# Shorter hand-overs between the three rounds: reordered tail of the first round, separate PSUM banks for the last tiles, and earlier finish steps in the later rounds

A Trainium2 kernel in raw Bass, reviewed for correctness before it was run.

## The reference

~~~python
import numpy as np
import jax
import jax.numpy as jnp
def _softmax(x, axis=-1):
    return jax.nn.softmax(x, axis=axis)
def _gelu(x):
    return jax.nn.gelu(x, approximate=True)
def _silu(x):
    return jax.nn.silu(x)
def _sigmoid(x):
    return jax.nn.sigmoid(x)
def _layernorm(x, axis=-1, eps=1e-05):
    m = jnp.mean(x, axis=axis, keepdims=True)
    v = jnp.var(x, axis=axis, keepdims=True)
    return (x - m) / jnp.sqrt(v + eps)
def _scatter_add(tgt, idx, src, axis=0):
    return tgt.at[idx].add(src)
def _segment_sum(src, seg, n):
    return jax.ops.segment_sum(src, seg, n)
kernel_name = 'mk_gnn_preln_d2_gnn_r8_32d1f5'
def setup_inputs(seed: int=0):
    np.random.seed(seed)
    _w = jnp.asarray
    def _rec_inputs():
        import jax
        import jax.numpy as jnp
        _gk = jax.random.key(seed)
        x = -0.0006008 + 1.001 * jax.random.normal(jax.random.fold_in(_gk, 1), (12500, 128), jnp.float32)
        src = jax.random.randint(jax.random.fold_in(_gk, 2), (200000,), 0, 12500, jnp.int32)
        dst = jax.random.randint(jax.random.fold_in(_gk, 3), (200000,), 0, 12500, jnp.int32)
        _o = jnp.argsort(dst, stable=True)
        src = src[_o]
        dst = dst[_o]
        edge_type_4 = jax.random.randint(jax.random.fold_in(_gk, 12), (200000,), 0, 4, jnp.int32)
        edge_weight = jax.random.uniform(jax.random.fold_in(_gk, 13), (200000,), jnp.float32, 0.0, 0.999996)
        return (x, src, dst, edge_type_4, edge_weight)
    x, src, dst, edge_type_4, edge_weight = _rec_inputs()
    def _L0_gnn_setup():
        import jax, jax.numpy as jnp
        import numpy as np
        NUM_RELATIONS = 4
        N_NODES = 2500
        N_EDGES = 40000
        F_IN = 128
        HID = 128
        EMB = 128
        def _rgcn_conv(x, src, dst, edge_type, edge_weight, W, root, bias):
            xj = x[src]
            m = jnp.zeros((xj.shape[0], W.shape[2]), dtype=x.dtype)
            for r in range(W.shape[0]):
                mask = (edge_type == r).astype(x.dtype)[:, None]
                m = m + mask * (xj @ W[r])
            m = m * edge_weight[:, None]
            out = jax.ops.segment_sum(m, dst, num_segments=x.shape[0])
            return out + x @ root + bias
        key = jax.random.key(seed)
        ks = jax.random.split(key, 10)
        return {'x': jax.random.normal(ks[0], (N_NODES, F_IN), dtype=jnp.float32), 'edge_index': jax.random.randint(ks[1], (2, N_EDGES), 0, N_NODES, dtype=jnp.int64 if jax.config.jax_enable_x64 else jnp.int32).astype(jnp.int32), 'edge_type': jax.random.randint(ks[2], (N_EDGES,), 0, NUM_RELATIONS).astype(jnp.int32), 'edge_weight': jax.random.uniform(ks[3], (N_EDGES,), dtype=jnp.float32), 'W1': jax.random.normal(ks[4], (NUM_RELATIONS, F_IN, HID), dtype=jnp.float32) * 0.05, 'root1': jax.random.normal(ks[5], (F_IN, HID), dtype=jnp.float32) * 0.05, 'b1': jax.random.normal(ks[6], (HID,), dtype=jnp.float32) * 0.05, 'W2': jax.random.normal(ks[7], (NUM_RELATIONS, HID, EMB), dtype=jnp.float32) * 0.05, 'root2': jax.random.normal(ks[8], (HID, EMB), dtype=jnp.float32) * 0.05, 'b2': jax.random.normal(ks[9], (EMB,), dtype=jnp.float32) * 0.05}
    _L0_gnn_all = _L0_gnn_setup()
    _L0_gnn_in = {k: v for k, v in _L0_gnn_all.items() if k in ('W1', 'root1', 'b1', 'W2', 'root2', 'b2')}
    del _L0_gnn_all
    def _L1_gnn_setup():
        import jax, jax.numpy as jnp
        import numpy as np
        N_NODES = 12500
        N_EDGES = 80000
        DIM = 128
        key = jax.random.key(seed)
        k1, k2, k3, k4, k5 = jax.random.split(key, 5)
        x = jax.random.normal(k1, (N_NODES, DIM), dtype=jnp.float32)
        edge_index = jax.random.randint(k2, (2, N_EDGES), 0, N_NODES, dtype=jnp.int64)
        edge_weight = jax.random.uniform(k3, (N_EDGES,), dtype=jnp.float32)
        W = jax.random.normal(k4, (DIM, DIM), dtype=jnp.float32) * (1.0 / np.sqrt(DIM))
        b = jax.random.normal(k5, (DIM,), dtype=jnp.float32) * 0.01
        return {'x': x, 'edge_index': edge_index, 'edge_weight': edge_weight, 'W': W, 'b': b}
    _L1_gnn_all = _L1_gnn_setup()
    _L1_gnn_in = {k: v for k, v in _L1_gnn_all.items() if k in ('W', 'b')}
    del _L1_gnn_all
    return {'x': x, 'src': src, 'dst': dst, 'edge_type_4': edge_type_4, 'edge_weight': edge_weight, 'L0_gnn_W1': _L0_gnn_in['W1'], 'L0_gnn_root1': _L0_gnn_in['root1'], 'L0_gnn_b1': _L0_gnn_in['b1'], 'L0_gnn_W2': _L0_gnn_in['W2'], 'L0_gnn_root2': _L0_gnn_in['root2'], 'L0_gnn_b2': _L0_gnn_in['b2'], 'L1_gnn_W': _L1_gnn_in['W'], 'L1_gnn_b': _L1_gnn_in['b']}
def reference(x, src, dst, edge_type_4, edge_weight, L0_gnn_W1, L0_gnn_root1, L0_gnn_b1, L0_gnn_W2, L0_gnn_root2, L0_gnn_b2, L1_gnn_W, L1_gnn_b):
    import jax
    import jax.numpy as jnp
    def _L0_gnn_ref(x, edge_index, edge_type, edge_weight, W1, root1, b1, W2, root2, b2):
        import jax, jax.numpy as jnp
        import numpy as np
        NUM_RELATIONS = 4
        N_NODES = 2500
        N_EDGES = 40000
        F_IN = 128
        HID = 128
        EMB = 128
        def _rgcn_conv(x, src, dst, edge_type, edge_weight, W, root, bias):
            xj = x[src]
            m = jnp.zeros((xj.shape[0], W.shape[2]), dtype=x.dtype)
            for r in range(W.shape[0]):
                mask = (edge_type == r).astype(x.dtype)[:, None]
                m = m + mask * (xj @ W[r])
            m = m * edge_weight[:, None]
            out = jax.ops.segment_sum(m, dst, num_segments=x.shape[0])
            return out + x @ root + bias
        src, dst = (edge_index[0], edge_index[1])
        ew = (edge_weight - edge_weight.min()) / (edge_weight.max() - edge_weight.min() + 1e-08)
        h = jax.nn.relu(_rgcn_conv(x, src, dst, edge_type, ew, W1, root1, b1))
        h = _rgcn_conv(h, src, dst, edge_type, ew, W2, root2, b2)
        return h
    def _L1_gnn_ref(x, edge_index, edge_weight, W, b):
        import jax, jax.numpy as jnp
        import numpy as np
        N_NODES = 12500
        N_EDGES = 80000
        DIM = 128
        row, col = (edge_index[0], edge_index[1])
        msgs = edge_weight[:, None] * x[row]
        agg = jax.ops.segment_sum(msgs, col, num_segments=x.shape[0])
        return agg @ W.T + b
    edge_index = jnp.stack([src, dst])
    h = jnp.maximum(_layernorm(x, axis=-1), 0.0)
    x = x + _L0_gnn_ref(h, edge_index, edge_type_4, edge_weight, L0_gnn_W1, L0_gnn_root1, L0_gnn_b1, L0_gnn_W2, L0_gnn_root2, L0_gnn_b2)
    h = jnp.maximum(_layernorm(x, axis=-1), 0.0)
    x = x + _L1_gnn_ref(h, edge_index, edge_weight, L1_gnn_W, L1_gnn_b)
    return x
_drawn_inputs = setup_inputs
def setup_inputs(seed=0):
    import zlib
    import numpy as np
    out = dict(_drawn_inputs(seed))
    spreads = {}
    factors = {'L1_gnn_b': 29.348}
    for name, (base, spread) in spreads.items():
        noise = np.random.default_rng([zlib.crc32(name.encode()), seed]).standard_normal(out[name].shape)
        drawn = base * np.exp(spread * noise) if base else spread * noise
        out[name] = jnp.asarray(drawn.astype(out[name].dtype))
    for name, factor in factors.items():
        out[name] = (out[name] * factor).astype(out[name].dtype)
    return out
~~~

## The kernel before

This version passed the check below.

Parts that the change does not touch are left out, as marked.

~~~python
import concourse.bass as bass
from concourse import mybir
from contextlib import ExitStack
P = 128
CG = 4
UG = 4
UC = CG * UG
RING = 4
NSLOT = RING * UC
W = 48
XR = 4
BT = 7
EARLY = 6
LN_EPS = 1e-5
RANGE_EPS = 1e-8
def build(nc, x, src, dst, etype, weight, W1, root1, b1, W2, root2, b2, W3, b3, out):
    fp32, bf16, i32 = mybir.dt.float32, mybir.dt.bfloat16, mybir.dt.int32
    ALU, ACT, AX = mybir.AluOpType, mybir.ActivationFunctionType, mybir.AxisListType.X
    REDUCE_MAX = bass.bass_isa.ReduceOp.max
    N, D = x.shape
    E = src.shape[0]
    R = W1.shape[0]
    RD = R * D
    NT = -(-N // P)
    last_rows = N - (NT - 1) * P
    ACC = max(NT * P, N + W)
    C = -(-E // P)
    tail_edges = E - (C - 1) * P
    NG = -(-C // CG)
    NU = -(-NG // UG)
    NI = -(-NU // RING)
    last_units = NU - (NI - 1) * RING
    last_chunks = C - (NU - 1) * UC
    CT = -(-C // P)
    MB = -(-CT // 4)
    RW = R * W
    NB = NT // BT
    RAW = RING * UG
    WIN = max(2 * UC * RW, 4 * CT * P)
    full = (CT - 1) * P
    rest = C - full - 1
    LIST_LOADS = (CT > 1) + (rest > 0) + 1 + (tail_edges < P)
# ... lines 43 to 45 left out
    table0 = nc.dram_tensor("table0", (N, D), fp32, kind="Internal").ap()
    table1 = nc.dram_tensor("table1", (NT * P, RD), fp32, kind="Internal").ap()
    table2 = nc.dram_tensor("table2", (NT * P, 2 * D), fp32, kind="Internal").ap()
    gathered = (table0, table1.rearrange("n (r d) -> (n r) d", d=D), table2.rearrange("n (a d) -> (n a) d", d=D))
    ctx = ExitStack()
    with ctx:
        def sb(name, shape, dt=fp32):
            return ctx.enter_context(nc.sbuf_tensor(name, shape, dt))
        def sem(name):
            return ctx.enter_context(nc.semaphore(name))
# ... lines 56 to 92 left out
        extm, extb = sb("extm", [5, 1]), sb("extb", [5, P])
        wscale = sb("wscale", [P, 1])
        small = sb("small", [1, 4])
        flag = sb("flag", [1, 1], i32)
        gtmp = sb("gtmp", [P, 6])
        bank = [ctx.enter_context(nc.psum_tensor(f"bank{k}", [P, 512], fp32)) for k in range(8)]
        list_ps, first_ps, base_ps, w3_ps, ext_ps, extg_ps = bank[4:8], bank[3], bank[0], bank[5], bank[6], bank[7]
        half_ps, mix_ps, wide_ps, own0_ps, turn_ps = bank[0:4], bank[4], bank[5], bank[6], bank[7]
        own_ps = turn_ps[:, P:2 * P]
        agg_ps, fin_ps = bank[0:4], bank[4:6]
        HC = UC // 2
        iota_ps = bank[6][:, 0:W]
        match_ps = bank[6][:, 64:64 + HC * W].rearrange("p (c w) -> p c w", w=W)
        s_first, s_first_f, s_first_t = sem("s_first"), sem("s_first_f"), sem("s_first_t")
        s_list = [sem(f"s_list{k}") for k in range(4)]
        s_weights = sem("s_weights")
        s_const, s_const_d = sem("s_const"), sem("s_const_d")
        s_cast_a, s_cast_d = sem("s_cast_a"), sem("s_cast_d")
        s_turned = sem("s_turned")
# ... lines 112 to 133 left out
        s_gs, s_gwindow, s_gagg, s_gagg_sb, s_gmix, s_gacc = (
            sem(n) for n in ("s_gs", "s_gwindow", "s_gagg", "s_gagg_sb", "s_gmix", "s_gacc"))
        def wait(eng, s, v):
            if isinstance(v, int) and v <= 0:
                return
            eng.wait_ge(s, v)
        def hold(eng, at=None):
            if not isinstance(at, int):
                eng.sem_inc(s_hold)
        def first(b, n):
            return isinstance(b, int) and b < n
        def units(unit, first_unit=0):
            for u in range(first_unit, NU):
                unit(u // RING, u % RING)
        def fours(eng, tile):
# ... lines 149 to 153 left out
            for v in range(NT % XR):
                tile(NT // XR * XR + v, v, NT // XR)
        def groups_of(u):
            return range(UG) if not isinstance(u, int) else range(min(UG, NG - u * UG))
        def chunks_of(u):
            return UC if not isinstance(u, int) else min(UC, C - u * UC)
        def group_chunks(u, q):
            return CG if not isinstance(u, int) else min(CG, C - (u * UG + q) * CG)
        def columns(t, n=1):
            return acc[:, bass.ds(t * P, n * P)]
        def row_base(r, slot):
            v, k = divmod(slot, UC)
            last = v < last_units - 1 or (v == last_units - 1 and k < last_chunks)
            return 16 * r * (NI - 1 + last)
        def pairs_of(s):
            return len(range(s, NT // 2, 2))
        def stored_by(r, s, n):
            return 16 * ((0, NT // 2, NT // 2 + pairs_of(s))[r] + n)
        def loaded_by(t, n):
            return 16 * (n + 1 + (isinstance(t, int) and t >= NT - 2))
        def x_loads(s):
            return 16 * (pairs_of(s) + ((NT // 2 - 1) % 2 == s))
        def block(b):
            return acc[:, b * BT * P:(b + 1) * BT * P].rearrange("p (t d) -> p t d", d=D)
        def block_parts(b):
            if b < NB - 1:
                return [(0, BT, P)]
            return [(0, BT - 1, P), (BT - 1, BT, last_rows)]
        ZB = EARLY
        TURNS = (1, 2, 0, 3)
        TABLED = [16 * sum(len(block_parts(b)) for b in bs) for bs in (range(ZB), range(ZB, NB))]
        def x_blocks(b):
# ... lines 186 to 188 left out
        def _(eng):
# ... lines 190 to 243 left out
            for t in range(NT):
                eng.wait_ge(s_fin_a, t + 1)
                eng.dma_start(table1[t * P:(t + 1) * P, :], st[:, t % 2, :]).then_inc(s_stored[t % 2], 16)
                if t % 2 == 1 and t - 1 + XR < NT:
                    eng.wait_ge(s_own, t + 1)
                    load_pair(x_rows, x, t - 1 + XR, s_load)
                    load_pair(h_rows, table0, t - 1 + XR, s_hload)
            for t in range(0, NT, 2):
                s = t // 2 % 2
                eng.wait_ge(s_fin_a, t + (NT + 2))
                eng.wait_ge(s_fin_d, t + 2)
                eng.dma_start(table2[t * P:(t + 2) * P, :].rearrange("(a p) d -> p a d", p=P),
                              st[:, s, :].rearrange("p (a d) -> p a d", a=2)).then_inc(s_stored[s], 16)
            def load_x2(t):
                s = t % XR
                eng.dma_start(x_rows[:, s:s + 2, :], table2[t * P:(t + 2) * P, D:2 * D].rearrange("(a p) d -> p a d", p=P)
                              ).then_inc(s_load[s // 2], 16)
            for s in range(2):
                eng.wait_ge(s_stored[s], stored_by(2, s, 0))
            eng.wait_ge(s_own, NT)
            for t in range(0, XR, 2):
                load_x2(t)
            for t in range(0, NT, 2):
                s = t // 2 % 2
                if t < NT - 2:
                    eng.wait_ge(s_fin_d, t + (NT + 2))
                    eng.dma_start(out[t * P:(t + 2) * P, :].rearrange("(a p) d -> p a d", p=P),
                                  st[:, s, 0:2 * D].rearrange("p (a d) -> p a d", a=2)).then_inc(s_stored[s], 16)
                else:
                    for k in range(2):
                        n = tile_rows(t + k)
                        eng.wait_ge(s_fin_d, t + k + (NT + 1))
                        eng.dma_start(out[(t + k) * P:(t + k) * P + n, :], st[0:n, s, k * D:(k + 1) * D]).then_inc(s_stored[s], 16)
                if t + XR < NT:
                    load_x2(t + XR)
            for s in range(2):
                eng.wait_ge(s_stored[s], stored_by(2, s, x_loads(s) // 16))
        @program.gpsimd
        def _(eng):
            eng.memset(ident[:, :], 0.0).then_inc(s_const, 1)
            eng.wait_ge(s_const, 1)
            eng.affine_select(out=ident[:, :], in_=ident[:, :], compare_op=ALU.not_equal, fill=1.0,
                              base=0, pattern=[[-1, P]], channel_multiplier=1).then_inc(s_const, 1)
            eng.iota(iota[:, :], [[1, RD]], base=0, channel_multiplier=0,
                     allow_small_or_imprecise_dtypes=True).then_inc(s_const, 1)
            eng.iota(first_node[:, :], [[P, NU], [0, UG]], base=0, channel_multiplier=0,
                     allow_small_or_imprecise_dtypes=True).then_inc(s_const, 1)
            def gather(table, slot, signal):
                eng.indirect_dma_start(
                    out=rows[:, slot, :], out_offset=None, in_=table[:, :],
                    in_offset=bass.IndirectOffsetOnAxis(ap=idx[:, slot:slot + 1], axis=0)).then_inc(signal, 16)
            def gather_unit(table, r, i, v):
                u = i * RING + v
                eng.wait_ge(s_idx, u + (r * NU + 1))
                for k in range(chunks_of(u)):
                    gather(table, v * UC + k, s_row[v * UC + k])
            for v in range(RING):
                gather_unit(x, 0, 0, v)
            eng.wait_ge(s_flag, 1)
            narrow = eng.value_load(flag[0:1, 0:1], min_val=0, max_val=1)
            def table_ready(r):
                if r == 0:
                    for k in range(2):
                        eng.wait_ge(s_tabled[k], TABLED[k])
                else:
                    for s in range(2):
                        eng.wait_ge(s_stored[s], stored_by(r, s, 0))
            def fast(r):
                table_ready(r)
                units(lambda i, v: gather_unit(gathered[r], r, i, v), first_unit=0 if r else RING)
            def general(r):
                table_ready(r)
                with eng.Fori(0, C) as c:
                    eng.wait_ge(s_gidx, c + (r * C + 1))
                    hold(eng)
# ... lines 319 to 329 left out
        def _(eng):
            def root_of_var(e, p, n):
                eng.wait_ge(s_mv, e + 1)
                eng.activation(std[:, p, 0:n], mv[:, p, 0:n, 1], ACT.Sqrt, bias=eps[:, 0:1]).then_inc(s_std, 1)
            def normalise(out_rows, in_rows, p, k):
                n = out_rows.shape[0]
                return eng.activation(out_rows, in_rows, ACT.Relu, bias=shift[0:n, p, k:k + 1], scale=rstd[0:n, p, k:k + 1])
            def table_rows(b, last):
                if b < last:
                    root_of_var(b + 1, (b + 1) % 2, BT)
                eng.wait_ge(s_shift, b + 1)
                for lo, hi, n in block_parts(b):
                    for t in range(lo, hi):
                        a = block(b)[0:n, t, :]
                        ins = normalise(a, a, b % 2, t)
                ins.then_inc(s_tab, 1)
            eng.wait_ge(s_const_d, N_CONST_D)
            root_of_var(0, 0, BT)
# ... lines 348 to 351 left out
            part = lists[0][0:C - full, full:full + P]
            eng.activation(part, part.bitcast(i32), ACT.Copy).then_inc(s_cast_a, 1)
            table_rows(EARLY - 1, EARLY - 1)
            def copy_lists(a):
                for t in range(MB):
# ... lines 357 to 359 left out
                    eng.activation((type_col if a == 0 else w_col)[:, t * 512:t * 512 + w], list_ps[n % 4][:, 0:w],
                                   ACT.Copy).then_inc(s_copied_a, 1)
            copy_lists(0)
            copy_lists(3)
# ... lines 364 to 366 left out
            def clear_early():
                eng.wait_ge(s_tabled[0], TABLED[0])
                eng.memzero(acc[:, 0:ZB * BT * P]).then_inc(s_zero, 1)
            eng.wait_ge(s_weights, 16 * N_WEIGHTS)
            eng.wait_ge(s_flag, 1)
            narrow = eng.value_load(flag[0:1, 0:1], min_val=0, max_val=1)
            def own_turned(t, s):
                eng.wait_ge(s_hturn, t + 1)
                wait(eng, s_own0, t - 1)
                eng.activation(hT[:, s, :], turn_ps[:, 0:P], ACT.Copy).then_inc(s_hT, 1)
            def prep(r, t, s):
                wait(eng, s_fin, t + (r * NT - 1))
                hold(eng, t)
                if r == 0:
                    eng.activation(tile_T[:, s, :], columns(t), ACT.Relu, bias=b1s[:, 0:1]).then_inc(s_prep, 1)
                else:
                    eng.activation(tile_T[:, s, :], columns(t), ACT.Copy).then_inc(s_prep, 1)
            def finish0(t, s, n):
                eng.wait_ge(s_fin, t + 1)
                wait(eng, s_stored[s], n * 16)
                eng.activation(st[:, s, :], wide_ps[:, :], ACT.Copy).then_inc(s_fin_a, 1)
                eng.wait_ge(s_own, t + 1)
                hold(eng, t)
                eng.activation(columns(t), own_ps, ACT.Identity, bias=b2s[:, 0:1]).then_inc(s_own_sb, 1)
            def finish1(t, v, n, events):
                s = v % 2
                root_of_var(t + events, s, 1)
                eng.wait_ge(s_shift, t + (events + 1))
                eng.wait_ge(s_stored[v // 2], n * 16 + stored_by(1, 0, 0))
                normalise(st[:, v // 2, s * 2 * D:s * 2 * D + D], fin_ps[s][:, 0:D], s, 0).then_inc(s_fin_a, 1)
            def first_round():
                def sums_out(u, v, h, w):
                    eng.wait_ge(s_half, u * 2 + (h + 1))
                    wait(eng, s_mix, u - 1)
                    eng.activation(sums[:, v % 2, 2 * h:2 * h + w, :].rearrange("p g w -> p (g w)"),
                                   half_ps[v % 2 * 2 + h][:, 0:w * RW], ACT.Copy).then_inc(s_sums, 1)
                def unit(i, v):
                    u = i * RING + v
                    for q in range(UG):
# ... lines 406 to 415 left out
                        if n:
                            eng.wait_ge(s_shift, NB + g + 1)
                            for k in range(n):
                                slot = rows[:, v * UC + q * CG + k, :]
                                ins = normalise(slot, slot, p, k)
                            ins.then_inc(s_norm, 1)
                        if q == 2 and u == 1:
                            clear_early()
                        if q == UG - 1 and not first(u, 2):
                            eng.wait_ge(s_acc, u * UG)
                            eng.wait_ge(s_own0_add, u - 1)
                            prep(0, u - 2, v % 2)
                units(unit)
                sums_out(NU - 1, NU - 1, 0, 2)
                sums_out(NU - 1, NU - 1, 1, NG - (NU - 1) * UG - 2)
                finish0(NT - 3, (NT - 3) % 2, (NT - 3) // 2)
                eng.wait_ge(s_acc, NG)
                eng.wait_ge(s_own0_add, NT)
                prep(0, NT - 2, (NT - 2) % 2)
                prep(0, NT - 1, (NT - 1) % 2)
                for t in range(NT - 2, NT):
                    finish0(t, t % 2, t // 2)
            def fast(r):
                def unit(i, v):
                    u = i * RING + v
                    if r == 1 and not first(u, 2):
                        finish1(u - 2, (u - 2) % XR, (u - 2) // XR, NB + RAW)
                    if not first(u, 1):
                        eng.wait_ge(s_acc, u * UG + (r * NG + UG) if not isinstance(u, int) else r * NG + min(u * UG + UG, NG))
                        prep(r, u - 1, (v - 1) % 2)
                units(unit)
                prep(r, NT - 1, (NT - 1) % 2)
                if r == 1:
                    for t in range(NT - 2, NT):
                        finish1(t, t % XR, t // XR, NB + RAW)
            def general(r):
                if r == 0:
                    clear_early()
                    with eng.Fori(0, C) as c:
                        with eng.Fori(0, NT) as v:
                            event = c * NT + v + 1
                            eng.wait_ge(s_gagg, event)
                            eng.activation(gagg, agg_ps[0][:, :], ACT.Copy).then_inc(s_gagg_sb, 1)
                eng.wait_ge(s_gacc, (r + 1) * C * NT)
                def tile(t, v, i):
# ... lines 461 to 478 left out
        def _(eng):
            eng.wait_ge(s_const, 2)
            eng.wait_ge(s_first_f, 1)
            eng.transpose(first_ps[:, 0:P], first_f, ident[:, :]).then_inc(s_first_t, 1)
            def copied(n):
                a, t = TURNS[n // MB], n % MB
                return (s_copied_a, t + 1 + (MB if a == 3 else 0)) if a in (0, 3) else (s_copied_d, (a - 1) * MB + t + 1)
            cast = ((s_cast_a, 1), (s_cast_d, 1), (s_cast_d, 2), (s_list[3], 16 * LIST_LOADS))
            for n in range(4 * MB):
                a, t4 = TURNS[n // MB], n % MB
                if n == 3 * MB:
                    eng.wait_ge(s_const_d, N_CONST_D)
                    eng.wait_ge(s_copied_d, 2 * MB)
                    eng.matmul(base_ps[:, 0:NG], row0[:, :], key_col[:, 0:C:CG], start=True, stop=True).then_inc(s_base, 1)
                if t4 == 0:
                    eng.wait_ge(*cast[a])
                if n >= 4:
                    eng.wait_ge(*copied(n - 4))
                for t in range(4 * t4, min(4 * t4 + 4, CT)):
                    k = min(P, C - t * P)
                    ins = eng.transpose(list_ps[n % 4][:, (t % 4) * P:(t % 4) * P + k], lists[a][0:k, t * P:(t + 1) * P],
                                        ident[0:k, 0:k])
                ins.then_inc(s_turned, 1)
            eng.wait_ge(s_copied_a, 2 * MB)
            eng.wait_ge(s_ext, 1)
            eng.transpose(ext_ps[0:5, 0:P], ext[:, :], ident[:, :]).then_inc(s_ext_t, 1)
            eng.wait_ge(s_ext_b, 1)
            eng.matmul(extg_ps[:, 0:5], extb[:, :], ident[0:5, 0:5], start=True, stop=True).then_inc(s_ext_t, 1)
            eng.wait_ge(s_weights, 16 * N_WEIGHTS)
            eng.transpose(w3_ps[:, 0:P], W3s[:, :], ident[:, :])
            eng.matmul(w3_ps[:, P:P + D], row0[:, :], b3z[:, :], start=True, stop=True).then_inc(s_w3, 1)
            eng.wait_ge(s_base_c, 1)
            eng.wait_ge(s_w3c, 1)
# ... lines 512 to 516 left out
                return ins
            def own_turn(i, t, slot):
                eng.wait_ge(s_hload[slot // 2], loaded_by(t, i))
                wait(eng, s_own_sb, t - 2)
                eng.transpose(turn_ps[:, 0:P], h_rows[:, slot, :], ident[:, :]).then_inc(s_hturn, 1)
            def own0(t, s):
                eng.wait_ge(s_hT, t + 1)
                wait(eng, s_own0_add, t)
                eng.matmul(own0_ps[:, 0:P], root1s[:, :], hT[:, s, :], start=True, stop=True).then_inc(s_own0, 1)
            def finish0(t, s, x_slot):
                eng.wait_ge(s_prep, t + 1)
                wait(eng, s_fin_a, t)
                eng.matmul(wide_ps[:, :], tile_T[:, s, :], W2s[:, :, :].rearrange("p r d -> p (r d)"),
                           start=True, stop=True).then_inc(s_fin, 1)
                wait(eng, s_own_sb, t)
                eng.matmul(own_ps, root2s[:, :], tile_T[:, s, :], start=True, stop=False)
                eng.matmul(own_ps, x_rows[:, x_slot, :], ident[:, :], start=False, stop=True).then_inc(s_own, 1)
            def finish(r, t, s):
                eng.wait_ge(s_prep, t + (r * NT + 1))
                if r == 1 and first(t, 2):
                    eng.wait_ge(s_fin_a, NT)
                    eng.wait_ge(s_acc, NG)
                elif r == 1:
                    eng.wait_ge(s_fin_a, t + (NT - 1))
                elif first(t, 2):
                    eng.wait_ge(s_fin_a, 2 * NT)
                wait(eng, s_fin_d, t + ((r - 1) * NT - 1))
                if r == 1:
                    eng.transpose(fin_ps[s][:, 0:D], tile_T[:, s, :], ident[:, :]).then_inc(s_fin, 1)
                else:
                    eng.matmul(fin_ps[s][:, 0:D], tile_T[:, s, :], W3T[:, :], start=True, stop=True).then_inc(s_fin, 1)
            def first_round():
                def mix_unit(u, v, w):
                    eng.wait_ge(s_sums, u * 2 + 2)
                    wait(eng, s_acc, u * UG)
                    mix(lambda k: sums[:, v % 2, 0:w, k * W:(k + 1) * W], w * W).then_inc(s_mix, 1)
                def unit(i, v):
                    u = i * RING + v
                    for q in range(UG):
                        h = q // 2
                        if q in groups_of(u):
# ... lines 558 to 560 left out
                            if q % 2 == 0:
                                wait(eng, s_sums, u * 2 + (h - 3))
                            if first(u, RING):
                                eng.wait_ge(s_norm, g + 1)
# ... lines 565 to 568 left out
                                ins = eng.matmul(half_ps[v % 2 * 2 + h][:, q % 2 * RW:(q % 2 + 1) * RW], rows[:, v * UC + q * CG + k, :],
                                                 wide[:, v % 2, q * CG + k, :], start=(k == 0), stop=(k == n - 1))
                            if q % 2 == 1 or q == groups_of(u)[-1]:
                                ins.then_inc(s_half, 1)
                        if q == 1:
                            own_turn(i, u, v)
                            if not first(u, 1):
                                mix_unit(u - 1, v - 1, UG)
                    own0(u, v % 2)
                    if not first(u, 2):
                        finish0(u - 2, v % 2, (v - 2) % XR)
                units(unit)
                mix_unit(NU - 1, NU - 1, NG - (NU - 1) * UG)
                for t in range(NT - 2, NT):
                    finish0(t, t % 2, t % XR)
            def fast(r):
                def unit(i, v):
                    u = i * RING + v
                    eng.wait_ge(s_window, u * 2 + ((r - 1) * 2 * NU + 2))
                    if not first(u, RING) or r > 1:
                        eng.wait_ge(s_acc, u * UG + (r * NG - (RING - 1) * UG) if not first(u, RING) else r * NG)
                    for q in groups_of(u):
                        n = group_chunks(u, q)
                        for k in range(n):
                            slot = v * UC + q * CG + k
                            eng.wait_ge(s_row[slot], i * 16 + (row_base(r, slot) + 16))
                            ins = eng.matmul(agg_ps[v][:, q * W:(q + 1) * W], rows[:, slot, :], window[:, slot, :],
                                             start=(k == 0), stop=(k == n - 1))
                    ins.then_inc(s_agg, 1)
                    if not first(u, 2):
                        finish(r, u - 2, v % 2)
                if r == 1:
                    eng.wait_ge(s_sums, 2 * NU)
                units(unit)
                for t in range(NT - 2, NT):
                    finish(r, t, t % 2)
            def general(r):
                with eng.Fori(0, C) as c:
                    eng.wait_ge(s_grow, c * 16 + (r * C * 16 + 16))
                    hold(eng)
                    with eng.Fori(0, NT) as v:
                        event = c * NT + v + (r * C * NT + 1)
                        eng.wait_ge(s_gwindow, event)
                        if r == 0:
                            eng.matmul(agg_ps[0][:, :], rows[:, 0, :], gwindow, start=True, stop=True).then_inc(s_gagg, 1)
                            eng.wait_ge(s_gagg_sb, event)
                            mix(lambda k: gagg[:, k * P:(k + 1) * P], P).then_inc(s_gmix, 1)
                        else:
                            eng.matmul(mix_ps[:, 0:P], rows[:, 0, :], gwindow[:, 0:P], start=True, stop=True).then_inc(s_gmix, 1)
                def tile(t, v, i):
                    if r == 0:
# ... lines 620 to 634 left out
        def _(eng):
            steps = [0]
            def link(ins):
                steps[0] += 1
                ins.then_inc(s_step, 1)
                eng.wait_ge(s_step, steps[0])
            eng.wait_ge(s_first, 16)
# ... lines 642 to 644 left out
            eng.memset(eps[:, :], LN_EPS).then_inc(s_const_d, 1)
            eng.memset(zeros[:, :], 0.0).then_inc(s_const_d, 1)
            eng.memset(row0[0:1, :], 1.0).then_inc(s_const_d, 1)
            eng.wait_ge(s_first_t, 1)
            for u in range(RING):
                eng.tensor_copy(idx[:, u * UC:(u + 1) * UC], first_ps[:, u * UC:(u + 1) * UC]).then_inc(s_idx, 1)
            def mean_and_var(e, p, sources):
                hold(eng, e)
                for k, rows_k in enumerate(sources):
                    ins = eng.bn_stats(stats[0:rows_k.shape[0], p, k, :], rows_k)
                ins.then_inc(s_stats, 1)
                eng.wait_ge(s_stats, e + 1)
                hold(eng, e)
                for k, rows_k in enumerate(sources):
                    n = rows_k.shape[0]
                    ins = eng.bn_aggr(mv[0:n, p, k, :], stats[0:n, p, k, :])
                ins.then_inc(s_mv, 1)
            def scale_and_shift(e, p, n):
                eng.wait_ge(s_std, e + 1)
                eng.reciprocal(rstd[:, p, 0:n], std[:, p, 0:n]).then_inc(s_rstd, 1)
# ... lines 665 to 736 left out
            eng.tensor_copy(W3T[:, :], w3_ps[:, 0:P])
            eng.tensor_copy(b3row[:, :], w3_ps[:, P:P + D]).then_inc(s_w3c, 1)
            def clear_rest():
                eng.wait_ge(s_tabled[1], TABLED[1])
                eng.memset(acc[:, ZB * BT * P:ACC], 0.0).then_inc(s_zero, 1)
            eng.wait_ge(s_flag, 1)
            narrow = eng.value_load(flag[0:1, 0:1], min_val=0, max_val=1)
# ... lines 744 to 746 left out
            def bases(u, n):
                return nc.values_load_multi_w_load_instructions(
                    base_i[0:1, bass.ds(u * UG, n)], engines=(mybir.EngineType.DVE,), min_val=0, max_val=N - 1,
                    skip_runtime_bounds_check_because="the lists name nodes of the graph alone")[1]
            def add(r, g, base, sums_ps):
                a = acc[:, bass.ds(base, W)]
                wait(eng, s_acc, g + r * NG)
                eng.tensor_tensor(a, a, sums_ps, ALU.add).then_inc(s_acc, 1)
            def add_own0(t):
                a = columns(t)
                eng.wait_ge(s_own0, t + 1)
                eng.tensor_tensor(a, a, own0_ps[:, 0:P], ALU.add).then_inc(s_own0_add, 1)
            def finish1(t, v, n, events):
                s = v % 2
                eng.wait_ge(s_fin, t + (NT + 1))
                mean_and_var(t + events, s, [fin_ps[s][:, 0:D]])
                eng.wait_ge(s_stored[v // 2], n * 16 + stored_by(1, 0, 0))
                eng.tensor_tensor(st[:, v // 2, s * 2 * D + D:s * 2 * D + 2 * D], fin_ps[s][:, 0:D], b3row[:, :], ALU.add).then_inc(s_fin_d, 1)
                eng.tensor_copy(columns(t), zeros[:, :]).then_inc(s_zero, 1)
                scale_and_shift(t + events, s, 1)
            def finish2(t, v, n):
                h, s = v // 2, v % 2
                eng.wait_ge(s_fin, t + (2 * NT + 1))
                eng.wait_ge(s_stored[h], n * 16 + stored_by(2, h, 0))
                eng.wait_ge(s_load[h], n * 16 + (x_loads(h) + 16))
                eng.tensor_tensor(st[:, h, s * D:(s + 1) * D], fin_ps[s][:, 0:D], x_rows[:, v, :], ALU.add).then_inc(s_fin_d, 1)
            def sums_ready(r):
                if r == 1:
                    eng.wait_ge(s_own_sb, NT)
                elif r == 2:
                    eng.wait_ge(s_zero, NT + 2)
            def table_rows(to, fr, r):
                if r == 2:
                    return eng.tensor_scalar(to, fr, 2.0, None, ALU.mult)
                return eng.tensor_copy(to, fr)
            def take_idx(code, c, v, n, r=0):
                table_rows(idx[:, v * UC:v * UC + n], code[:, bass.ds(c, n)], r).then_inc(s_idx, 1)
            def first_round():
                def adds(u, v, w):
                    base = bases(u, w)
                    if first(u, 1):
                        clear_rest()
                        eng.wait_ge(s_zero, 2)
                    eng.wait_ge(s_mix, u + 1)
                    wait(eng, s_own0_add, u)
                    for q in range(w):
                        add(0, u * UG + q, base[q], mix_ps[:, q * W:(q + 1) * W])
                def unit(i, v):
                    u = i * RING + v
                    for q in range(UG):
# ... lines 797 to 803 left out
                        if n:
                            if q == 0 and not first(u, 2):
                                eng.wait_ge(s_half, u * 2 - 2)
                            for k in range(n):
                                c = u * UC + (q * CG + k)
                                ins = eng.tensor_scalar(wide[:, v % 2, q * CG + k, :], iota[:, 0:RW], key0[:, bass.ds(c, 1)],
                                                        sw_col[:, bass.ds(c, 1)], ALU.is_equal, ALU.mult)
                            ins.then_inc(s_wide, 1)
                            if raw:
                                scale_and_shift(NB + g, p, n)
# ... lines 814 to 818 left out
                        if q == 3 and not first(u, 1):
                            eng.wait_ge(s_acc, u * UG)
                            add_own0(u - 1)
                    if u == 2 * RING:
                        codes()
                units(unit)
                adds(NU - 1, NU - 1, NG - (NU - 1) * UG)
                eng.wait_ge(s_acc, NG)
                add_own0(NT - 1)
            def fast(r):
                code, wt = (code_col, sw_col) if r < 2 else (src_col, w_col)
                def weigh(c, v, h, n, u):
                    lo, n = h * HC, min(HC, n - h * HC)
                    slots = window[:, v * UC + lo:v * UC + lo + n, :]
                    part = u * 2 + ((r - 1) * 2 * NU + h + 1)
                    wait(eng, s_window, part - 1)
                    eng.tensor_tensor(match_ps[:, 0:n, :], iota_ps.unsqueeze(1).to_broadcast([P, n, W]),
                                      rel[:, bass.ds(c + lo, n)].unsqueeze(2).to_broadcast([P, n, W]),
# ... lines 837 to 841 left out
                if r == 1:
                    eng.wait_ge(s_half, 2 * NU)
                    eng.wait_ge(s_own0_add, NT)
                    link(eng.tensor_copy(iota_ps, iota[:, 0:W]))
                for u in range(RING):
                    take_idx(code, u * UC, u, UC, r)
                for u in range(RING):
                    for h in range(2):
                        weigh(u * UC, u, h, UC, u)
                sums_ready(r)
                def unit(i, v):
                    u = i * RING + v
                    eng.wait_ge(s_agg, u + ((r - 1) * NU + 1))
                    ahead = not isinstance(u, int) or u + RING < NU
                    n = chunks_of(u + RING) if ahead else 0
                    c = u * UC + RING * UC
                    base = bases(u, len(groups_of(u)))
                    for q in groups_of(u):
                        add(r, u * UG + q, base[q], agg_ps[v][:, q * W:(q + 1) * W])
                        if ahead and q == 0:
                            take_idx(code, c, v, n, r)
                        if ahead and q in (1, 2):
                            weigh(c, v, q - 1, n, u + RING)
                    if not first(u, 2):
                        finish(u - 2, (u - 2) % XR, (u - 2) // XR)
                def finish(t, v, n):
                    if r == 1:
                        finish1(t, v, n, NB + RAW)
                    else:
                        finish2(t, v, n)
                units(unit)
                for t in range(NT - 2, NT):
                    finish(t, t % XR, t // XR)
            def general(r):
                code, weights = ((src_col, sw_col), (code_col, sw_col), (src_col, w_col))[r]
                if r == 0:
                    codes()
                    eng.wait_ge(s_clear, 1)
                    clear_rest()
                    eng.wait_ge(s_zero, 2)
                sums_ready(r)
                pre, per = 3, 8 if r == 0 else 2
                with eng.Fori(0, C) as c:
# ... lines 885 to 888 left out
                    eng.tensor_copy(wt, weights[:, bass.ds(c, 1)]).then_inc(s_gs, 1)
                    eng.tensor_scalar(ty, type_col[:, bass.ds(c, 1)], float(P), 1.0, ALU.mult, ALU.add).then_inc(s_gs, 1)
                    with eng.Fori(0, NT) as v:
                        event = c * NT + v + (r * C * NT + 1)
# ... lines 893 to 895 left out
                        if r == 0:
# ... lines 897 to 900 left out
                            eng.tensor_tensor(ok, ok, key, ALU.mult).then_inc(s_gs, 1)
                            eng.tensor_tensor(at, at, ty, ALU.add).then_inc(s_gs, 1)
                            eng.wait_ge(s_gs, so_far + 5)
                            eng.tensor_tensor(at, at, ok, ALU.mult).then_inc(s_gs, 1)
                            eng.wait_ge(s_gs, so_far + 6)
                            eng.tensor_scalar(at, at, -1.0, None, ALU.add).then_inc(s_gs, 1)
                        eng.wait_ge(s_gs, so_far + (per - 1))
                        width = RD if r == 0 else P
                        eng.tensor_scalar(gwindow[:, 0:width], iota[:, 0:width], at, wt,
                                          ALU.is_equal, ALU.mult).then_inc(s_gwindow, 1)
                        eng.tensor_scalar(start, start, float(P), None, ALU.add).then_inc(s_gs, 1)
                        a = columns(v)
                        eng.wait_ge(s_gmix, event)
                        eng.tensor_tensor(a, a, mix_ps[:, 0:P], ALU.add).then_inc(s_gacc, 1)
                        eng.wait_ge(s_gacc, event)
                def tile(t, v, i):
# ... lines 917 to 930 left out
N_CONST_D = 3
N_WEIGHTS = 8
_INS = ['x', 'src', 'dst', 'edge_type_4', 'edge_weight', 'L0_gnn_W1', 'L0_gnn_root1', 'L0_gnn_b1', 'L0_gnn_W2',
        'L0_gnn_root2', 'L0_gnn_b2', 'L1_gnn_W', 'L1_gnn_b']
def kernel(**inputs):
# ... lines 936 to 941 left out
    for name in _INS:
        a = _np.ascontiguousarray(inputs[name])
        arrays[f"in_{name}_dram"] = a
        args.append(nc.dram_tensor(f"in_{name}_dram", a.shape, _mybir.dt.from_np(a.dtype), kind="ExternalInput").ap())
    x = inputs['x']
    args.append(nc.dram_tensor("out_0_dram", tuple(x.shape), _mybir.dt.float32, kind="ExternalOutput").ap())
# ... lines 948 to 951 left out
~~~

## The change

The change aims to shorten the serial stretches where one round ends and the next begins. The last two tiles of the first round get PSUM banks of their own (`wide_of`), so their wide products need not wait for each other. Their wide and own parts are split so that the table rows leave for DRAM first. The last tile of the later rounds uses the idle bank 7 (`fin_of`), and the last two tiles of round 1 share one layer-norm event. Inside the later rounds, each tile's finish moves between the aggregation matmuls on the tensor engine and ahead of the sums on the vector engine.

~~~diff
--- before.py
+++ after.py
@@ -98,9 +98,9 @@
         bank = [ctx.enter_context(nc.psum_tensor(f"bank{k}", [P, 512], fp32)) for k in range(8)]
         list_ps, first_ps, base_ps, w3_ps, ext_ps, extg_ps = bank[4:8], bank[3], bank[0], bank[5], bank[6], bank[7]
         half_ps, mix_ps, wide_ps, own0_ps, turn_ps = bank[0:4], bank[4], bank[5], bank[6], bank[7]
         own_ps = turn_ps[:, P:2 * P]
-        agg_ps, fin_ps = bank[0:4], bank[4:6]
+        agg_ps, fin_ps, end_ps = bank[0:4], bank[4:6], bank[7]
         HC = UC // 2
         iota_ps = bank[6][:, 0:W]
         match_ps = bank[6][:, 64:64 + HC * W].rearrange("p (c w) -> p c w", w=W)
         s_first, s_first_f, s_first_t = sem("s_first"), sem("s_first_f"), sem("s_first_t")
@@ -172,8 +172,12 @@
         def loaded_by(t, n):
             return 16 * (n + 1 + (isinstance(t, int) and t >= NT - 2))
         def x_loads(s):
             return 16 * (pairs_of(s) + ((NT // 2 - 1) % 2 == s))
+        def fin_of(t, s):
+            return end_ps if isinstance(t, int) and t == NT - 1 else fin_ps[s]
+        def wide_of(t):
+            return half_ps[t - (NT - 2)] if isinstance(t, int) and t >= NT - 2 else wide_ps
         def block(b):
             return acc[:, b * BT * P:(b + 1) * BT * P].rearrange("p (t d) -> p t d", d=D)
         def block_parts(b):
             if b < NB - 1:
@@ -305,9 +309,9 @@
                 if r == 0:
                     for k in range(2):
                         eng.wait_ge(s_tabled[k], TABLED[k])
                 else:
-                    for s in range(2):
+                    for s in ((1, 0) if r == 1 else (0, 1)):
                         eng.wait_ge(s_stored[s], stored_by(r, s, 0))
             def fast(r):
                 table_ready(r)
                 units(lambda i, v: gather_unit(gathered[r], r, i, v), first_unit=0 if r else RING)
@@ -380,21 +384,33 @@
                 if r == 0:
                     eng.activation(tile_T[:, s, :], columns(t), ACT.Relu, bias=b1s[:, 0:1]).then_inc(s_prep, 1)
                 else:
                     eng.activation(tile_T[:, s, :], columns(t), ACT.Copy).then_inc(s_prep, 1)
-            def finish0(t, s, n):
+            def wide_out(t, s, n):
                 eng.wait_ge(s_fin, t + 1)
                 wait(eng, s_stored[s], n * 16)
-                eng.activation(st[:, s, :], wide_ps[:, :], ACT.Copy).then_inc(s_fin_a, 1)
+                eng.activation(st[:, s, :], wide_of(t)[:, :], ACT.Copy).then_inc(s_fin_a, 1)
+            def own_out(t):
                 eng.wait_ge(s_own, t + 1)
                 hold(eng, t)
                 eng.activation(columns(t), own_ps, ACT.Identity, bias=b2s[:, 0:1]).then_inc(s_own_sb, 1)
+            def finish0(t, s, n):
+                wide_out(t, s, n)
+                own_out(t)
             def finish1(t, v, n, events):
                 s = v % 2
                 root_of_var(t + events, s, 1)
                 eng.wait_ge(s_shift, t + (events + 1))
                 eng.wait_ge(s_stored[v // 2], n * 16 + stored_by(1, 0, 0))
-                normalise(st[:, v // 2, s * 2 * D:s * 2 * D + D], fin_ps[s][:, 0:D], s, 0).then_inc(s_fin_a, 1)
+                normalise(st[:, v // 2, s * 2 * D:s * 2 * D + D], fin_of(t, s)[:, 0:D], s, 0).then_inc(s_fin_a, 1)
+            def finish1_last(events):
+                t = NT - 2
+                h = t // 2 % 2
+                root_of_var(t + events, 0, 2)
+                eng.wait_ge(s_shift, t + (events + 1))
+                eng.wait_ge(s_stored[h], t // XR * 16 + stored_by(1, 0, 0))
+                for k in range(2):
+                    normalise(st[:, h, k * 2 * D:k * 2 * D + D], fin_of(t + k, k)[:, 0:D], 0, k).then_inc(s_fin_a, 1)
             def first_round():
                 def sums_out(u, v, h, w):
                     eng.wait_ge(s_half, u * 2 + (h + 1))
                     wait(eng, s_mix, u - 1)
@@ -427,15 +443,18 @@
                             prep(0, u - 2, v % 2)
                 units(unit)
                 sums_out(NU - 1, NU - 1, 0, 2)
                 sums_out(NU - 1, NU - 1, 1, NG - (NU - 1) * UG - 2)
-                finish0(NT - 3, (NT - 3) % 2, (NT - 3) // 2)
+                wide_out(NT - 3, (NT - 3) % 2, (NT - 3) // 2)
                 eng.wait_ge(s_acc, NG)
                 eng.wait_ge(s_own0_add, NT)
                 prep(0, NT - 2, (NT - 2) % 2)
                 prep(0, NT - 1, (NT - 1) % 2)
+                own_out(NT - 3)
                 for t in range(NT - 2, NT):
-                    finish0(t, t % 2, t // 2)
+                    wide_out(t, t % 2, t // 2)
+                for t in range(NT - 2, NT):
+                    own_out(t)
             def fast(r):
                 def unit(i, v):
                     u = i * RING + v
                     if r == 1 and not first(u, 2):
@@ -445,10 +464,9 @@
                         prep(r, u - 1, (v - 1) % 2)
                 units(unit)
                 prep(r, NT - 1, (NT - 1) % 2)
                 if r == 1:
-                    for t in range(NT - 2, NT):
-                        finish1(t, t % XR, t // XR, NB + RAW)
+                    finish1_last(NB + RAW)
             def general(r):
                 if r == 0:
                     clear_early()
                     with eng.Fori(0, C) as c:
@@ -522,16 +540,21 @@
             def own0(t, s):
                 eng.wait_ge(s_hT, t + 1)
                 wait(eng, s_own0_add, t)
                 eng.matmul(own0_ps[:, 0:P], root1s[:, :], hT[:, s, :], start=True, stop=True).then_inc(s_own0, 1)
-            def finish0(t, s, x_slot):
+            def wide_in(t, s):
                 eng.wait_ge(s_prep, t + 1)
-                wait(eng, s_fin_a, t)
-                eng.matmul(wide_ps[:, :], tile_T[:, s, :], W2s[:, :, :].rearrange("p r d -> p (r d)"),
+                if not isinstance(t, int) or t < NT - 2:
+                    wait(eng, s_fin_a, t)
+                eng.matmul(wide_of(t)[:, :], tile_T[:, s, :], W2s[:, :, :].rearrange("p r d -> p (r d)"),
                            start=True, stop=True).then_inc(s_fin, 1)
+            def own_in(t, s, x_slot):
                 wait(eng, s_own_sb, t)
                 eng.matmul(own_ps, root2s[:, :], tile_T[:, s, :], start=True, stop=False)
                 eng.matmul(own_ps, x_rows[:, x_slot, :], ident[:, :], start=False, stop=True).then_inc(s_own, 1)
+            def finish0(t, s, x_slot):
+                wide_in(t, s)
+                own_in(t, s, x_slot)
             def finish(r, t, s):
                 eng.wait_ge(s_prep, t + (r * NT + 1))
                 if r == 1 and first(t, 2):
                     eng.wait_ge(s_fin_a, NT)
@@ -541,11 +564,11 @@
                 elif first(t, 2):
                     eng.wait_ge(s_fin_a, 2 * NT)
                 wait(eng, s_fin_d, t + ((r - 1) * NT - 1))
                 if r == 1:
-                    eng.transpose(fin_ps[s][:, 0:D], tile_T[:, s, :], ident[:, :]).then_inc(s_fin, 1)
+                    eng.transpose(fin_of(t, s)[:, 0:D], tile_T[:, s, :], ident[:, :]).then_inc(s_fin, 1)
                 else:
-                    eng.matmul(fin_ps[s][:, 0:D], tile_T[:, s, :], W3T[:, :], start=True, stop=True).then_inc(s_fin, 1)
+                    eng.matmul(fin_of(t, s)[:, 0:D], tile_T[:, s, :], W3T[:, :], start=True, stop=True).then_inc(s_fin, 1)
             def first_round():
                 def mix_unit(u, v, w):
                     eng.wait_ge(s_sums, u * 2 + 2)
                     wait(eng, s_acc, u * UG)
@@ -574,14 +597,17 @@
                             own_turn(i, u, v)
                             if not first(u, 1):
                                 mix_unit(u - 1, v - 1, UG)
                     own0(u, v % 2)
+                    if u == NU - 1:
+                        mix_unit(u, v, NG - u * UG)
                     if not first(u, 2):
                         finish0(u - 2, v % 2, (v - 2) % XR)
                 units(unit)
-                mix_unit(NU - 1, NU - 1, NG - (NU - 1) * UG)
                 for t in range(NT - 2, NT):
-                    finish0(t, t % 2, t % XR)
+                    wide_in(t, t % 2)
+                for t in range(NT - 2, NT):
+                    own_in(t, t % 2, t % XR)
             def fast(r):
                 def unit(i, v):
                     u = i * RING + v
                     eng.wait_ge(s_window, u * 2 + ((r - 1) * 2 * NU + 2))
@@ -593,13 +619,15 @@
                             slot = v * UC + q * CG + k
                             eng.wait_ge(s_row[slot], i * 16 + (row_base(r, slot) + 16))
                             ins = eng.matmul(agg_ps[v][:, q * W:(q + 1) * W], rows[:, slot, :], window[:, slot, :],
                                              start=(k == 0), stop=(k == n - 1))
-                    ins.then_inc(s_agg, 1)
-                    if not first(u, 2):
-                        finish(r, u - 2, v % 2)
+                        if q == groups_of(u)[-1]:
+                            ins.then_inc(s_agg, 1)
+                        if q == 1 and not first(u, 2):
+                            finish(r, u - 2, v % 2)
                 if r == 1:
                     eng.wait_ge(s_sums, 2 * NU)
+                    eng.wait_ge(s_fin_a, NT)
                 units(unit)
                 for t in range(NT - 2, NT):
                     finish(r, t, t % 2)
             def general(r):
@@ -758,19 +786,31 @@
                 eng.tensor_tensor(a, a, own0_ps[:, 0:P], ALU.add).then_inc(s_own0_add, 1)
             def finish1(t, v, n, events):
                 s = v % 2
                 eng.wait_ge(s_fin, t + (NT + 1))
-                mean_and_var(t + events, s, [fin_ps[s][:, 0:D]])
+                mean_and_var(t + events, s, [fin_of(t, s)[:, 0:D]])
                 eng.wait_ge(s_stored[v // 2], n * 16 + stored_by(1, 0, 0))
-                eng.tensor_tensor(st[:, v // 2, s * 2 * D + D:s * 2 * D + 2 * D], fin_ps[s][:, 0:D], b3row[:, :], ALU.add).then_inc(s_fin_d, 1)
+                eng.tensor_tensor(st[:, v // 2, s * 2 * D + D:s * 2 * D + 2 * D], fin_of(t, s)[:, 0:D], b3row[:, :], ALU.add).then_inc(s_fin_d, 1)
                 eng.tensor_copy(columns(t), zeros[:, :]).then_inc(s_zero, 1)
                 scale_and_shift(t + events, s, 1)
+            def finish1_last(events):
+                t = NT - 2
+                h = t // 2 % 2
+                eng.wait_ge(s_fin, t + (NT + 2))
+                mean_and_var(t + events, 0, [fin_of(t + k, k)[:, 0:D] for k in range(2)])
+                eng.wait_ge(s_stored[h], t // XR * 16 + stored_by(1, 0, 0))
+                for k in range(2):
+                    eng.tensor_tensor(st[:, h, k * 2 * D + D:k * 2 * D + 2 * D], fin_of(t + k, k)[:, 0:D], b3row[:, :],
+                                      ALU.add).then_inc(s_fin_d, 1)
+                scale_and_shift(t + events, 0, 2)
+                for k in range(2):
+                    eng.tensor_copy(columns(t + k), zeros[:, :]).then_inc(s_zero, 1)
             def finish2(t, v, n):
                 h, s = v // 2, v % 2
                 eng.wait_ge(s_fin, t + (2 * NT + 1))
                 eng.wait_ge(s_stored[h], n * 16 + stored_by(2, h, 0))
                 eng.wait_ge(s_load[h], n * 16 + (x_loads(h) + 16))
-                eng.tensor_tensor(st[:, h, s * D:(s + 1) * D], fin_ps[s][:, 0:D], x_rows[:, v, :], ALU.add).then_inc(s_fin_d, 1)
+                eng.tensor_tensor(st[:, h, s * D:(s + 1) * D], fin_of(t, s)[:, 0:D], x_rows[:, v, :], ALU.add).then_inc(s_fin_d, 1)
             def sums_ready(r):
                 if r == 1:
                     eng.wait_ge(s_own_sb, NT)
                 elif r == 2:
@@ -850,29 +890,32 @@
                         weigh(u * UC, u, h, UC, u)
                 sums_ready(r)
                 def unit(i, v):
                     u = i * RING + v
-                    eng.wait_ge(s_agg, u + ((r - 1) * NU + 1))
                     ahead = not isinstance(u, int) or u + RING < NU
                     n = chunks_of(u + RING) if ahead else 0
                     c = u * UC + RING * UC
                     base = bases(u, len(groups_of(u)))
+                    if not first(u, 2):
+                        finish(u - 2, (u - 2) % XR, (u - 2) // XR)
+                    eng.wait_ge(s_agg, u + ((r - 1) * NU + 1))
                     for q in groups_of(u):
                         add(r, u * UG + q, base[q], agg_ps[v][:, q * W:(q + 1) * W])
                         if ahead and q == 0:
                             take_idx(code, c, v, n, r)
                         if ahead and q in (1, 2):
                             weigh(c, v, q - 1, n, u + RING)
-                    if not first(u, 2):
-                        finish(u - 2, (u - 2) % XR, (u - 2) // XR)
                 def finish(t, v, n):
                     if r == 1:
                         finish1(t, v, n, NB + RAW)
                     else:
                         finish2(t, v, n)
                 units(unit)
-                for t in range(NT - 2, NT):
-                    finish(t, t % XR, t // XR)
+                if r == 1:
+                    finish1_last(NB + RAW)
+                else:
+                    for t in range(NT - 2, NT):
+                        finish2(t, t % XR, t // XR)
             def general(r):
                 code, weights = ((src_col, sw_col), (code_col, sw_col), (src_col, w_col))[r]
                 if r == 0:
                     codes()
~~~

## The check

The check is the build for the chip, then a run in the instruction-level simulator with its race detector on. The run must end, and the outputs must be finite and agree with the reference within bounds. The ways it can end:

A. it passes
B. a data race: two accesses to the same memory (SBUF, PSUM or DRAM) that nothing orders, a PSUM bank conflict among them
C. a semaphore race: a wait that different increments can meet, or an increment or clear that is not ordered with a wait and can change what the wait sees
D. deadlock or hang: instructions wait on each other for ever, whether the build finds the cycle, the simulator stops, or the run times out
E. NaN or inf turns up in an output or on the way
F. wrong values: finite, but they differ from the reference by more than the check allows
G. a read of memory that was never written or still holds another tile's data, or an access out of bounds
H. the build refuses the kernel: no space, an operand or instruction that the hardware rules do not allow, or a check of the builder such as low-precision accumulation
I. the chip stops the program with an error

## The review, before the run

The sizes are NT = NU = 98, NG = 391 and UG = 4, and the last unit has 3 groups. `units` is a Python loop, so `u` is always an int. Sorted destinations should take the fast path.

**Banks for the last wide products.** `wide_of(96)` and `wide_of(97)` are banks 0 and 1.
- Unit 96 was the last to write them as `half_ps`. `sums_out(96)` read them, and `mix_unit(96)` waited `s_sums` ≥ 194 before `wide_in(96)`.
- Round 1 reuses them as `agg_ps` behind the new `eng.wait_ge(s_fin_a, NT)`. Safe.

**Bank 7 as `end_ps`.**
- `own_turned(97)` read columns 0:128 before `own0(97)`, through `s_hT`.
- The last `own_out` precedes round 1's `s_prep` increments on the scalar engine. Safe.

**`finish1_last`.**
- The event number is 96 + 30 = 126, and all earlier events are used once. `s_mv` and `s_shift` reach 127, as waited.
- `s_fin` is awaited at 196. `s_fin_a` ends at 196, `s_fin_d` at 98 and `s_zero` at 100, matching the later waits.
- Vector reads of both PSUM tiles precede `s_shift`, so the scalar reads do not collide with them.

**Rounds 1 and 2, finish moved.**
- PE `finish(u-2)` at q == 1 needs `prep(u-2)`, which needs the sums of unit u-1. Those come from PE unit u-1, so there is no cycle.
- q == 1 exists in the last unit, and `s_agg` still increments once per unit.
- Zeroing `columns(u-2)` before the sums of unit u is safe. `prep` already treats tile t as complete after unit t+1.

**Deadlock at the end of round 0.**
- `mix_unit(97)` now precedes `finish0(95)`. It needs `sums_out(97)`, which needs only `s_half` 196 and earlier work.
- `own_in(96)` needs `own_out(95)`, and `own_in(97)` needs `own_out(96)`. Both come in a workable order.

**`tile_T` at the end of round 0, the least trusted place.** `tile_T` has two slots. Tile 95 and tile 97 share slot 1. PE reads a slot twice: in `wide_in`, which increments `s_fin`, and in `own_in` through `eng.matmul(own_ps, root2s[:, :], tile_T[:, s, :], start=True, stop=False)`, whose group increments `s_own`.

`prep(0, 97)` waits only `wait(eng, s_fin, t + (r * NT - 1))`, that is `s_fin` ≥ 96. That proves `wide_in(95)` is done and says nothing of `own_in(95)`. The old code was protected twice:
- The scalar engine ran all of `finish0(95)` first, including `eng.wait_ge(s_own, t + 1)` = 96.
- PE ran `finish0(95)` before `mix_unit(97)`, so `s_acc` ≥ 391 also implied it.

Both protections are gone. `own_out(NT - 3)` now stands after both `prep` calls, and `mix_unit(97)` stands before `finish0(95)`. The scalar waits from `wide_out(95)` up to `prep(0, 97)` are, apart from the lower `s_fin` 95 in `prep(0, 96)`:
- `s_fin` 96, met by `wide_in(95)`;
- `s_stored[1]` 47·16, met by the store of tile 93;
- `s_acc` 391, which reaches PE only through `mix_unit(97)`;
- `s_own0_add` 98, which reaches PE through `own0(97)` and `mix_unit(97)`.

Every one of these PE instructions comes before `own_in(95)`. The last `s_own` value the scalar engine has seen is 95, from tile 94. The scalar write of `tile_T[:, 1, :]` for tile 97 is therefore unordered with PE's read of the same bytes for tile 95.

The timing is kind. The matmul directly follows the wide one, while the scalar engine first copies 512 columns and runs `prep(0, 96)`. Values would probably be right, but a detector that judges by ordering should report the pair. `prep(0, 96)` is fine: slot 0 was tile 94, and `s_own` 95 was waited.

**Other points.** The swapped waits in `table_ready` are harmless. Shapes, dtypes and arithmetic are unchanged, apart from two tiles sharing a statistics event in separate k slots.

Chances: A 13, B 77, C 2, D 3, E 1, F 2, G 1, H 1, I 0.

Forecast: B

## The result

The version failed with a data race.

~~~text
RaceCondition: Single-core race (core 0)
WRITE(tile_T) without proper synchronization with prior op READ(tile_T) which is PE instruction #2496, but this WRITE is only synchronized with PE instructions through #2495.
Prior Instruction I-24282 :  PE Matmult wait:S[s_own_sb]>=95 out=[dt.float32@bank7_set+128:[[512, 128], [1, 128]]] in=[dt.float32@tile_T_set+128:[[256, 128], [1, 128]], dt.float32@root2s_set:[[128, 128], [1, 128]]] start_tensor_calc=True stop_tensor_calc=False tile_size=(128, 128) tile_position=(0, 0) 
Current Instruction I-17299 : ACT Activation wait:S[s_fin]>=96 out=[dt.float32@tile_T_set+128:[[256, 128], [1, 128]]] in=[dt.float32@acc_set+12416:[[12548, 128], [1, 128]], dt.float32@b1s_set:[[1, 128], [1, 1]], 1, 0] func=ActivationFunctionType.Relu  update:S[s_prep]++1
~~~

## The repair

A later version passed the same check. Against the failing version:

~~~diff
--- before.py
+++ after.py
@@ -442,18 +442,19 @@
                             eng.wait_ge(s_own0_add, u - 1)
                             prep(0, u - 2, v % 2)
                 units(unit)
                 sums_out(NU - 1, NU - 1, 0, 2)
                 sums_out(NU - 1, NU - 1, 1, NG - (NU - 1) * UG - 2)
                 wide_out(NT - 3, (NT - 3) % 2, (NT - 3) // 2)
                 eng.wait_ge(s_acc, NG)
                 eng.wait_ge(s_own0_add, NT)
                 prep(0, NT - 2, (NT - 2) % 2)
+                eng.wait_ge(s_own, NT - 2)
                 prep(0, NT - 1, (NT - 1) % 2)
                 own_out(NT - 3)
                 for t in range(NT - 2, NT):
                     wide_out(t, t % 2, t // 2)
                 for t in range(NT - 2, NT):
                     own_out(t)
             def fast(r):
                 def unit(i, v):
                     u = i * RING + v
~~~

## Why

**The fault.** `tile_T` has two slots, and tile `t` uses slot `t % 2`. N = 12500 gives NT = 98, so tiles 95 and 97 share slot 1. For each tile of round 0 the tensor engine reads the slot in two steps. `wide_in` reads it and increments `s_fin`. `own_in` then reads it again in `eng.matmul(own_ps, root2s[:, :], tile_T[:, s, :], start=True, stop=False)`, and the second matmul of that group increments `s_own`.

The slot is free only after that second read. `prep` waits for the first one alone, in `wait(eng, s_fin, t + (r * NT - 1))`.

**How the message arises.**
- The prior instruction waits for `s_own_sb` ≥ 95, writes bank 7 at +128 and reads `tile_T` at +128. `wait(eng, s_own_sb, t)` with that value makes it the first matmul of `own_in` for tile 95.
- The current instruction waits for `s_fin` ≥ 96, reads `acc` at 12416 = 97 · 128 and writes `tile_T` at +128. That is `prep(0, 97)`, since 97 − 1 = 96.
- The 96th increment of `s_fin` comes from `wide_in(95)`, the matmul just before `own_in(95)` in PE order. This fits "only synchronized with PE instructions through #2495" against a read at #2496.

**What used to order the two.** The old code had two separate orderings.
- The scalar engine ran the whole of `finish0(NT - 3, …)` before the tail `prep` calls. That includes `eng.wait_ge(s_own, t + 1)`, which is 96.
- The tensor engine ran `finish0(95)` inside unit 97, before `mix_unit(NU - 1, …)`. The scalar engine's `eng.wait_ge(s_acc, NG)` needs the sums from that mix, so it also implied that `own_in(95)` was done.

The change removed both. `own_out(NT - 3)` moved behind both `prep` calls. The last `mix_unit` moved ahead of `finish0(u - 2, …)`. The waits left before `prep(0, 97)` need no PE work beyond what precedes `own_in(95)`: `s_fin` 96 by `wide_in(95)`, `s_acc` 391 through `mix_unit(97)`, and `s_own0_add` 98 through `own0(97)`.

Tile 96 is not exposed in the same way. Its slot was last used by tile 94, whose own part the scalar engine took out earlier with `s_own` ≥ 95.

**The repair.** It is one line before `prep(0, NT - 1, …)`: `eng.wait_ge(s_own, NT - 2)`. The 96th increment of `s_own` is on the second matmul of `own_in(95)`, which follows the reading matmul in PE order. The slot has then been read before the scalar engine overwrites it.

This cures the fault, because it adds exactly the missing edge from the last reader to the next writer. It cannot deadlock. `own_in(95)` needs `s_own_sb` ≥ 95, which comes from tile 94's `own_out`, earlier in the scalar engine's order. It also stands behind `mix_unit(97)`, whose inputs are the `sums_out` calls, earlier too. The repaired version passed.

**Not involved.** `wide_of`, `fin_of`, `end_ps`, `finish1_last`, the swapped waits in `table_ready` and the moved finish steps of rounds 1 and 2 stayed as they were in the version that passed.

**Not settled.** By the code, putting back either old ordering alone would also order the pair; that was not run. Whether any value came out wrong in the failing version is not shown, because the detector stopped it.

## On a chip

The race is real, since nothing in the code orders the write after the read, and the Trainium skill's architecture overview ("The Big Picture") counts unsynchronised concurrent access to one memory by independent engines as a real hazard. If the write won, the root term of tile 95 would be computed at least partly from tile 97's rows, and nothing in the code would report it. By the code the matmul directly follows the wide one while the scalar engine first does a 512-column copy and another `prep`, so the right values may usually come out; no chip run is shown.

## The review in hindsight

The forecast was right and named the pair that the tool reported, down to tile, slot and the writer's wait on `s_fin` ≥ 96. The deciding step was to treat `tile_T` as a buffer with two readers and to ask what `s_fin` proves: "That proves `wide_in(95)` is done and says nothing of `own_in(95)`."

It then listed the waits from `wide_out(95)` to `prep(0, 97)` and traced each one back to what meets it, a store for `s_stored[1]` and PE instructions for the others, with the finding "Every one of these PE instructions comes before `own_in(95)`." This mattered because `s_acc` 391 looks like a strong barrier and had been one before `mix_unit` moved.

It also separated tile 96 from tile 97 by slot and count, and the repair agrees: the new wait stands between the two `prep` calls. The remark that values would probably be right is still untested.

## What to carry to other kernels

When a combined step is split and its halves are moved, list every reader of each reused buffer and check that the next writer is ordered after all of them, not just after the first. A wait that names one semaphore may have covered another read only through program order on some engine, so after moving instructions on either engine, work out again what each remaining wait proves. Here two independent orderings protected one slot, and one change removed both.
